# A change to a kernel

A Trainium2 kernel in raw Bass. Each change is traced through the code before it is run; then its result is given, and at the end why.

## The inputs

The reference program's inputs, by name, type and shape:

~~~text
x: float32 [128, 64, 256]
cond_2048: float32 [128, 512]
itok_S_0_1023: int32 [64]
mask_BxS_ik0: int32 [128, 64]
L0_cond_norm_scale: float32 [256]
L0_cond_norm_bias: float32 [256]
L0_cond_Wq: float32 [256, 256]
L0_cond_bq: float32 [256]
L0_cond_Wk: float32 [256, 256]
L0_cond_bk: float32 [256]
L0_cond_Wv: float32 [256, 256]
L0_cond_bv: float32 [256]
L0_cond_film_emb_W: float32 [512, 512]
L0_cond_film_emb_b: float32 [512]
L0_cond_film_norm_scale: float32 [256]
L0_cond_film_norm_bias: float32 [256]
L0_cond_film_out_W: float32 [256, 256]
L0_cond_film_out_b: float32 [256]
L1_cond_W_ada: float32 [512, 768]
L1_cond_b_ada: float32 [768]
L1_cond_gamma: float32 [256]
L1_cond_beta: float32 [256]
L1_cond_W_in: float32 [256, 1024]
L1_cond_conv_w: float32 [512, 1, 4]
L1_cond_conv_b: float32 [512]
L1_cond_W_xp: float32 [512, 96]
L1_cond_W_dt: float32 [64, 512]
L1_cond_b_dt: float32 [512]
L1_cond_A_log: float32 [512, 16]
L1_cond_D_param: float32 [512]
L1_cond_W_out: float32 [512, 256]
~~~

## The kernel

This version passes the check below. Parts that the changes do not touch are left out, as marked.

~~~python
from contextlib import ExitStack
import concourse.bass as bass
from concourse import mybir
ALU = mybir.AluOpType
ACT = mybir.ActivationFunctionType
AX = mybir.AxisListType
F32 = mybir.dt.float32
I32 = mybir.dt.int32
P = 128
BATCH, STEPS, D = 128, 64, 256
COND = 512
HEADS = 16
DH = D // HEADS
FB = D // P
TILES = BATCH * STEPS // P
SEQS = P // STEPS
DI, DS, DTR, TAPS = 512, 16, 64, 4
CB = DI // P
KC = COND // P
T = 4
# ... lines 21 to 29 stand in the diff
XRING = 4
def build(nc, x, cond, itok, mask, norm_scale, norm_bias, Wq, bq, Wk, bk, Wv, bv,
          film_W, film_b, film_norm_scale, film_norm_bias, film_out_W, film_out_b,
          W_ada, b_ada, gamma, beta, W_in, conv_w, conv_b, W_xp, W_dt, b_dt, A_log, D_param, W_out, out):
    x_tok = x.rearrange("b t f -> (b t) f")
    mask_flat = mask.rearrange("b t -> (b t)")
    resid = nc.dram_tensor("resid", (BATCH * STEPS, D), F32, kind="Internal").ap()
    normed = nc.dram_tensor("normed", (BATCH * STEPS, D), F32, kind="Internal").ap()
    ssm_out = nc.dram_tensor("ssm_out", (BATCH, STEPS, D), F32, kind="Internal").ap()
    resid_seq = resid.rearrange("(b t) f -> b t f", t=STEPS)
    normed_seq = normed.rearrange("(b t) f -> b t f", t=STEPS)
    with ExitStack() as ctx:
        def sem(name):
            return ctx.enter_context(nc.semaphore(name))
        def sb(name, shape, stack=ctx, dt=F32):
            return stack.enter_context(nc.sbuf_tensor(name, shape, dt))
        ident = sb("ident", [P, P])
        ones_row = sb("ones_row", [1, P])
        order = sb("order", [1, STEPS], dt=I32)
        w_in = sb("w_in", [P, FB, 2 * DI])
        w_xp = sb("w_xp", [P, CB, DTR + 2 * DS])
        w_dt = sb("w_dt", [DTR, DI])
        w_out = sb("w_out", [P, CB, D])
        d_diag = sb("d_diag", [P, CB, P])
        decay_rate = sb("decay_rate", [P, CB, DS])
        taps = sb("taps", [P, CB, TAPS])
        col = sb("col", [P, 32])
        conv_bias, dt_bias, d_col = (col[:, 4 * i:4 * i + 4] for i in range(3))
        ns_col, nb_col, bk_col, fns_col, fnb_col = (col[:, 12 + 2 * i:14 + 2 * i] for i in range(5))
        fb_col = col[:, 22:26]
        mod_scale = sb("mod_scale", [P, D])
        mod_shift = sb("mod_shift", [P, D])
        mod_gate = sb("mod_gate", [P, D])
# ... lines 63 to 99 left out
        kmax = sb("kmax", [P, FB * SEQS], attn_mem)
        ksum = sb("ksum", [P, FB * SEQS], attn_mem)
        krec = sb("krec", [P, FB * SEQS], attn_mem)
# ... lines 103 to 107 left out
        fth = sb("fth", [P, D], attn_mem)
        fs = sb("fs", [P, FB, P], attn_mem)
        x1 = sb("x1", [P, 2, D], attn_mem)
        xh = sb("xh", [P, 2, D], attn_mem)
# ... lines 112 to 130 stand in the diff
        fin_r = sb("fin_r", [P, 2, 8, D], end_mem)
        fin_y = sb("fin_y", [P, 2, 8, D], end_mem)
# ... lines 133 to 141 stand in the diff
        s_attn_w = sem("attention_weights_loaded")
        s_cond = sem("conditioning_loaded")
        s_ssm_w = sem("mamba_weights_loaded")
        s_pool = sem("pool_constants")
# ... lines 146 to 159 left out
        block = ctx.enter_context(nc.Block())
        def apart(eng):
            eng.sem_inc(s_apart, 1)
        def later(eng, s, tile, need=1):
            eng.wait_ge(s, tile + need)
        def reuse(eng, s, tile, slots):
            if not isinstance(tile, int) or tile >= slots:
                eng.wait_ge(s, tile + (1 - slots))
        def attention_iterations(eng, iteration):
            for j in range(4):
                iteration(j, j, [s for s in range(5) if j - s >= 0])
            with eng.Fori(4, TILES - 3, 4) as j0:
                for u in range(4):
                    iteration(j0 + u, u, [0, 1, 2, 3, 4])
            for j in range(TILES, TILES + 4):
                iteration(j, j % 4, [s for s in range(5) if j - s < TILES])
        s_xg = sem("rows_gathered")
        s_side_filled = sem("side_filled")
        s_side_moved = sem("side_moved")
        s_modulated = sem("modulated")
        s_carried = sem("conv_carry_copied")
        s_tap = sem("conv_taps_added")
        s_tap0 = sem("conv_first_tap")
        s_xtanh, s_xs = sem("x_tanh"), sem("xs_ready")
        s_ztanh, s_zs = sem("z_tanh"), sem("zs_ready")
        s_softexp, s_dt = sem("softplus_steps"), sem("dt_ready")
        s_dtxT = sem("dt_times_x")
        s_decay = sem("decay_ready")
# ... lines 188 to 195 stand in the diff
        s_zmul = sem("z_times_tanh")
        s_yo = sem("y_rows_ready")
        s_y_out = [sem(f"y_rows_stored{i}") for i in range(2)]
        s_prep = sem("mamba_constants")
        s_prep_a = sem("mamba_constants_scalar")
        s_fin_r = [sem(f"final_resid_loaded{i}") for i in range(2)]
# ... lines 202 to 240 stand in the diff
        def mamba_bodies(eng, body):
            body(-1, 1, False, False, True)
            body(0, 0, False, True, True)
            with eng.Fori(1, CHUNKS - 2, 2) as c0:
                for u in range(2):
                    body(c0 + u, (1 + u) % 2, True, True, True)
# ... lines 247 to 270 stand in the diff
                eng.wait_ge(s_xh_out[q], 16 * TILES // 2 + 16)
        FIN = 8
        def mamba_sync(sp):
            attention_over(sp)
            sp.wait_ge(s_step, 5)
            def gather(c):
                for t in range(T):
# ... lines 278 to 294 stand in the diff
                for u in range(2):
                    body(c0 + u, (1 + u) % 2, True, True, True)
            for c in range(CHUNKS - 3, CHUNKS + 1):
                body(c, c % 2, True, c < CHUNKS, c < CHUNKS - 1)
            for q in range(2):
                sp.wait_ge(s_y_out[q], 16 * CHUNKS + 16)
            def group(g, p):
                for t in range(FIN):
                    row = sp.value_load(order[0:1, bass.ds(g * FIN + t, 1)], min_val=0, max_val=STEPS - 1)
                    sp.dma_start(fin_y[:, p, t:t + 1, :], ssm_out[:, bass.ds(row, 1), :]).then_inc(s_fin_y[p], 16)
                sp.dma_start(fin_r[:, p, :, :], resid_seq[:, bass.ds(g * FIN, FIN), :]).then_inc(s_fin_r[p], 16)
            def store(g, p):
                sp.wait_ge(s_sum, g + 1)
                sp.dma_start(out[:, bass.ds(g * FIN, FIN), :], fin_r[:, p, :, :]).then_inc(s_out, 16)
# ... lines 309 to 313 left out
                    group(g + 1, (g + 1) % 2)
                store(g, g % 2)
            sp.wait_ge(s_out, 16 * (STEPS // FIN))
# ... lines 317 to 399 stand in the diff
                    for t in range(T):
                        mm = pe.transpose(side[:, t * P:(t + 1) * P], xg[:, t, k * P:(k + 1) * P], ident[:, :])
# ... lines 402 to 417 stand in the diff
                    mm = pe.matmul(side[:, :], w_dt[:, k * P:(k + 1) * P], dtrT[:, :], start=True, stop=True)
                elif kind == "x":
                    pe.wait_ge(s_dtxT, (c + 2) * CB)
                    for m in range(CB):
                        mm = pe.transpose(side[:, m * P:(m + 1) * P], tmp[:, m, k * P:(k + 1) * P], ident[:, :])
                if piece == pieces - 1:
                    mm.then_inc(s_side_filled, 1)
            def body(c, par, post, scan, pre):
                for i in range(ITEMS):
                    if i + 2 < ITEMS:
                        if scan:
# ... lines 429 to 436 stand in the diff
                    if i >= LAG and scan:
                        sum_state(c, i - LAG)
                    if i < LAG and post:
                        sum_state(c - 1, i - LAG + ITEMS)
            mamba_bodies(pe, body)
        def mamba_scalar(act):
            attention_over(act)
# ... lines 444 to 462 stand in the diff
                    ins = act.activation(raw[:, k, (TAPS - 1) * P:], side[:, :], ACT.Copy)
                elif kind == "dtr":
                    ins = act.activation(dtrT[:, :], side[0:DTR, :], ACT.Copy)
                elif kind == "bc":
# ... lines 467 to 523 stand in the diff
            ve.wait_ge(s_ssm_w, 16 * 6)
            ve.tensor_scalar(w_xp[:, :, 0:DTR], w_xp[:, :, 0:DTR], 0.5, None, ALU.mult).then_inc(s_step, 1)
            ve.tensor_scalar(w_xp[:, :, DTR:DTR + DS], w_xp[:, :, DTR:DTR + DS], 0.25, None, ALU.mult)\
                .then_inc(s_step, 1)
            ve.tensor_scalar(w_xp[:, :, DTR + DS:], w_xp[:, :, DTR + DS:], 0.5, None, ALU.mult).then_inc(s_step, 1)
            for m in range(CB):
                ve.tensor_scalar(d_diag[:, m, :], ident[:, :], d_col[:, m:m + 1], 0.5, ALU.mult, ALU.mult)\
                    .then_inc(s_step, 1)
            ve.wait_ge(s_prep_a, 1)
            ve.tensor_scalar(decay_rate[:, :, :], decay_rate[:, :, :], -1.0, None, ALU.mult).then_inc(s_step, 1)
            ve.memset(state[:, :, :], 0.0).then_inc(s_step, 1)
            ve.wait_ge(s_step, 19 + 9)
# ... lines 536 to 600 stand in the diff
            mamba_bodies(ve, body)
            for g in range(STEPS // FIN):
                p = g % 2
                ve.wait_ge(s_fin_r[p], 16 * (g // 2 + 1))
                ve.wait_ge(s_fin_y[p], 16 * FIN * (g // 2 + 1))
                ve.tensor_tensor(fin_r[:, p, :, :], fin_r[:, p, :, :], fin_y[:, p, :, :], ALU.add).then_inc(s_sum, 1)
        @block.sync
        def _(sp):
            with nc.allow_non_contiguous_dma(reason="short per-feature vectors"):
                for dst, src in ((ns_col, norm_scale), (nb_col, norm_bias), (bk_col, bk),
                                 (fns_col, film_norm_scale), (fnb_col, film_norm_bias), (fb_col, film_b),
                                 (conv_bias, conv_b), (dt_bias, b_dt), (d_col, D_param)):
# ... lines 613 to 617 left out
            sp.dma_start(gamma_bc[:, :], gamma.rearrange("(a n) -> a n", a=1).to_broadcast([P, D])).then_inc(s_cond, 16)
            sp.dma_start(beta_bc[:, :], beta.rearrange("(a n) -> a n", a=1).to_broadcast([P, D])).then_inc(s_cond, 16)
# ... lines 620 to 626 left out
            def iteration(j, u, stages):
                if 0 in stages:
                    reuse(sp, S["x1_ready"], j, XRING)
                    apart(sp)
                    sp.dma_start(xt[:, u, :], x_tok[bass.ts(j, P), :]).then_inc(s_x[u], 16)
# ... lines 632 to 636 left out
                if 4 in stages:
# ... lines 638 to 640 left out
                    sp.dma_start(resid[bass.ts(k, P), :], x1[:, p, :]).then_inc(s_x1_out[p], 16)
                    later(sp, S["xh_ready"], k)
                    apart(sp)
                    sp.dma_start(normed[bass.ts(k, P), :], xh[:, p, :]).then_inc(s_xh_out[p], 16)
                if isinstance(j, int) and j == 3:
# ... lines 646 to 648 left out
                    sp.dma_start(decay_rate[:, :, :], A_log.rearrange("(c p) n -> p c n", p=P)).then_inc(s_ssm_w, 16)
                    sp.dma_start(taps[:, :, :], conv_w.rearrange("(c p) o k -> p c (o k)", p=P)).then_inc(s_ssm_w, 16)
# ... lines 651 to 653 left out
        def _(gp):
            gp.memset(ident[:, :], 0.0).then_inc(s_pool, 1)
            gp.memset(head_mask[:, :, :], 1.0).then_inc(s_pool, 1)
            gp.memset(half_pow[:, :], -0.5).then_inc(s_pool, 1)
            gp.memset(ones_row[:, :], 1.0).then_inc(s_pool, 1)
            gp.wait_ge(s_pool, 4)
# ... lines 660 to 664 left out
            gp.wait_ge(s_pool, 6)
            gp.affine_select(out=hm, in_=hm, compare_op=ALU.is_ge, fill=0.0, base=DH - 1,
                             pattern=[[0, 4], [DH, P // DH], [0, DH]], channel_multiplier=-1).then_inc(s_pool, 1)
            gp.wait_ge(s_pool, 7)
# ... lines 669 to 686 left out
        def _(pe):
            pe.wait_ge(s_pool, 7)
            pe.wait_ge(s_ve, 1)
            for c in range(KC):
                mm = pe.transpose(bank[0][:, c * P:(c + 1) * P], cond_s[:, c * P:(c + 1) * P], ident[:, :])
            mm.then_inc(s_pe, 1)
            pe.wait_ge(s_ve, 2)
            pe.transpose(bank[1][:, 0:TILES], mask_f[:, :], ident[0:STEPS, 0:STEPS]).then_inc(s_pe, 1)
            pe.wait_ge(s_ae, 2)
            for m in range(4):
                for c in range(KC):
                    mm = pe.matmul(bank[2][:, m * P:(m + 1) * P], film_w[:, c, m * P:(m + 1) * P], cond_T[:, c, :],
                                   start=(c == 0), stop=(c == KC - 1))
            mm.then_inc(s_pe, 1)
            for dst, a, b in ((bank[3], 0, 2 * D), (bank[4], 2 * D, 3 * D)):
                pe.matmul(dst[:, 0:b - a], ones_row[:, :], b_mod[:, a:b], start=True, stop=False)
                for c in range(KC):
                    mm = pe.matmul(dst[:, 0:b - a], cond_T[:, c, :], ada_w[:, c, a:b], start=False,
# ... lines 705 to 708 left out
            def heads_product(p, q):
                rows = slice(q * STEPS, (q + 1) * STEPS)
                for h in range(FB):
                    mm = pe.matmul(b_at[:, (q * FB + h) * P:(q * FB + h + 1) * P], vt[rows, p, h * P:(h + 1) * P],
                                   kq[rows, p, h * P:(h + 1) * P], start=True, stop=True)
                return mm
            def iteration(j, u, stages):
# ... lines 716 to 722 left out
                if 1 in stages:
# ... lines 724 to 726 left out
                    for m in range(FB):
                        for c in range(FB):
                            mm = pe.matmul(b_kT[:, m * P:(m + 1) * P], w_k[:, c, m * P:(m + 1) * P],
# ... lines 730 to 734 left out
                if 1 in stages:
# ... lines 736 to 738 left out
                    for c in range(FB):
                        mm = pe.matmul(b_qvp[:, :], xnT[:, p1, c, :], w_qv[:, c, :], start=False, stop=(c == FB - 1))
                    mm.then_inc(S["qv_ready"], 1)
                if 2 in stages:
# ... lines 743 to 745 left out
                    for i in range(4):
                        q, h = i // FB, i % FB
                        mm = pe.matmul(b_y[q * STEPS:(q + 1) * STEPS, h * P:(h + 1) * P],
# ... lines 749 to 751 left out
                if 0 in stages:
                    later(pe, S["x_norm"], j)
                    reuse(pe, S["xnT_ready"], j, 1)
                    for c in range(FB):
                        mm = pe.transpose(b_xT[:, c * P:(c + 1) * P], xn[:, c * P:(c + 1) * P], ident[:, :])
# ... lines 757 to 823 left out
        def _(ve):
# ... lines 825 to 877 left out
            def iteration(j, u, stages):
# ... lines 879 to 888 left out
                if 3 in stages:
                    later(ve, S["ynT_ready"], j3)
                    reuse(ve, S["film_act"], j3, 1)
                    for c in range(FB):
                        for q in range(SEQS):
                            a = c * P + q * STEPS
                            ins = ve.tensor_scalar(fu[:, a:a + STEPS], b_ynT[:, a:a + STEPS],
                                                   film_s[:, c, bass.ds(j3 * SEQS + q, 1)],
                                                   film_t[:, c, bass.ds(j3 * SEQS + q, 1)], ALU.mult, ALU.add)
                    ins.then_inc(S["film_in"], 1)
                if 1 in stages:
# ... lines 900 to 902 left out
                    for c in range(FB):
                        ins = ve.scalar_tensor_tensor(kk[:, c * SEQS:(c + 1) * SEQS, :].rearrange("p a b -> p (a b)"),
                                                      b_kT[:, c * P:(c + 1) * P], bk_col[:, c:c + 1], mneg[:, p1, :],
                                                      ALU.add, ALU.add)
                    ins.then_inc(S["k_biased"], 1)
# ... lines 908 to 918 left out
                if 0 in stages:
                    later(ve, S["x_rstd"], j)
                    reuse(ve, S["xT_ready"], j, 1)
                    ve.tensor_scalar(xn[:, :], xt[:, u, :], mv[:, 0, p0, 0:1], rstd[:, 0, p0, 0:1],
                                     ALU.subtract, ALU.mult).then_inc(S["x_norm"], 1)
# ... lines 924 to 926 left out
                if 3 in stages:
                    later(ve, S["film_tanh"], j3)
                    reuse(ve, S["proj_ready"], j3, 1)
                    ve.scalar_tensor_tensor(fs[:, :, :].rearrange("p a b -> p (a b)"), fth[:, :], 1.0, fu[:, :],
                                            ALU.add, ALU.mult).then_inc(S["film_act"], 1)
# ... lines 932 to 947 left out
                if 1 in stages:
                    later(ve, S["k_exp"], j1)
                    ve.tensor_reduce(ksum[:, :], kk, AX.X, ALU.add).then_inc(S["k_sum"], 1)
# ... lines 951 to 960 left out
                if 2 in stages:
                    later(ve, S["y_rstd"], j2)
                    reuse(ve, S["ynT_ready"], j2, 1)
                    ve.tensor_scalar(yn[:, :], yt[:, :], mv[:, 1, p2, 0:1], rstd[:, 1, p2, 0:1],
                                     ALU.subtract, ALU.mult).then_inc(S["y_norm"], 1)
                if 3 in stages:
# ... lines 967 to 971 left out
                    norm(x1[:, p3, :], 2, p3, j3, "x1_stats", "x1_meanvar")
# ... lines 973 to 980 left out
_OUTS = [((BATCH, STEPS, D), 'float32')]
def kernel(**inputs):
    import numpy as _np
# ... lines 984 to 990 stand in the diff
        arrays[f"in_{name}_dram"] = a
        args.append(nc.dram_tensor(f"in_{name}_dram", a.shape, _mybir.dt.from_np(a.dtype), kind="ExternalInput").ap())
    for i, (shape, dtype) in enumerate(_OUTS):
        dt = _mybir.dt.from_np(_np.dtype(dtype))
        args.append(nc.dram_tensor(f"out_{i}_dram", shape, dt, kind="ExternalOutput").ap())
    build(nc, *args)
    r = _run(nc, [arrays], core_ids=[0])
    got = tuple(r.results[0][f"out_{i}_dram"] for i in range(len(_OUTS)))
    return got[0]
~~~

## The check

Each version is built for the chip and then run in the instruction-level simulator with its race detector on. The run must end, and the outputs must be finite and agree with the reference within bounds. A version can fail by a data race, a semaphore race, a deadlock, NaN or inf, wrong values, a read of memory that it has not written, or a refusal by the build. The simulator fills memory that was never written with NaN and refuses most reads of bytes that still belong to an earlier tile.

## Change 1, to the kernel above

~~~diff
--- before.py
+++ after.py
@@ -21,9 +21,12 @@
 CHUNKS = STEPS // T
 TOK = T * P
 ITEMS = DS * T
-PAIR = 2 * T
-DECAY_BANKS = 3
-ON_SCALAR = (3, 7, 11, 15)
+GROUP = 4
+HALF = T // 2
+BLOCK = GROUP * HALF
+BLOCKS = ITEMS // BLOCK
+HTOK = HALF * P
+DECAY_BANKS = 4
 RING = 8
 LAG = 5
 EPS = 1e-5
@@ -112,19 +115,19 @@
         attn_mem.close()
         ssm_mem = ExitStack()
         xg = sb("xg", [P, T, D], ssm_mem)
-        hT = sb("hT", [P, 2, FB, TOK], ssm_mem)
+        hT = sb("hT", [P, FB, TOK], ssm_mem)
         raw = sb("raw", [P, CB, (TAPS - 1) * P + TOK], ssm_mem)
-        xs = sb("xs", [P, CB, TOK], ssm_mem)
+        xs = sb("xs", [P, 2, CB, TOK], ssm_mem)
         tmp = sb("tmp", [P, CB, TOK], ssm_mem)
         dtrT = sb("dtrT", [DTR, TOK], ssm_mem)
         bc = sb("bc", [P, 2, T, 2 * DS], ssm_mem)
         dtT = sb("dtT", [P, 2, CB, TOK], ssm_mem)
         dtx = sb("dtx", [P, 2, T, DI], ssm_mem)
-        zs = sb("zs", [P, CB, TOK], ssm_mem)
-        decay = sb("decay", [P, 4, CB, TOK], ssm_mem)
+        zs = sb("zs", [P, 2, CB, TOK], ssm_mem)
+        decay = sb("decay", [P, 2, GROUP, CB, HTOK], ssm_mem)
         scaled = sb("scaled", [P, RING, DI], ssm_mem)
         state = sb("state", [P, DS, DI], ssm_mem)
-        fresh = sb("fresh", [P, 2, T - 1, DI], ssm_mem)
+        fresh = sb("fresh", [P, GROUP, DI], ssm_mem)
         yo = sb("yo", [P, 2, 2, D], ssm_mem)
         ssm_mem.close()
         end_mem = ExitStack()
@@ -133,9 +136,9 @@
         end_mem.close()
         bank = [ctx.enter_context(nc.psum_tensor(f"bank{i}", [P, 512], F32)) for i in range(8)]
         b_xT, b_qvp, b_kT, b_kq, b_at, b_y, b_ynT, b_fo_ps = bank
-        y_bank = bank[0:4]
-        dec_bank = bank[4:7]
-        side = bank[7]
+        y_bank = bank[0:HALF]
+        dec_bank = bank[2:2 + DECAY_BANKS]
+        side_bank = bank[6:8]
         s_x = [sem(f"x_loaded{i}") for i in range(XRING)]
         s_mk = [sem(f"mask_row_loaded{i}") for i in range(2)]
         s_cols = sem("columns_loaded")
@@ -188,8 +191,7 @@
         s_turned = sem("decay_turned")
         s_kept = sem("state_decayed")
         s_state = sem("state_updated")
-        s_scaled_p = sem("state_scaled_by_gpsimd")
-        s_scaled_a = sem("state_scaled_by_scalar")
+        s_scaled = sem("state_scaled")
         s_summed = sem("scaled_state_summed")
         s_skip = sem("skip_term_added")
         s_gated = sem("y_gated")
@@ -202,39 +204,42 @@
         s_fin_y = [sem(f"final_y_loaded{i}") for i in range(2)]
         s_sum = sem("final_sum")
         s_out = sem("out_stored")
-        JOBS = ("out0 h0 h1 out1 u0 u1 u2 u3 z0 z1 z2 z3 "
-                "dtr dt0 dt1 dt2 dt3 bc x0 x1 x2 x3").split()
-        SLOTS = dict(zip(JOBS, ((6, 7, 8), (10,), (12,), (14, 15, 16),
-                                (18, 19), (20, 21), (22, 23), (24, 25),
-                                (26, 27), (28, 29), (30, 31), (32, 33),
-                                (36, 37, 38, 39), (41,), (43,), (45,), (47,), (50, 51, 52, 53),
-                                (60,), (61,), (62,), (63,))))
-        TAP_SLOT = 20
+        JOBS = ("h0 h1 u0 u1 u2 u3 out1 z0 z1 z2 z3 "
+                "dtr dt0 dt1 dt2 dt3 bc out0 x0 x1 x2 x3").split()
+        SLOTS = dict(zip(JOBS, ((0,), (1,), (3, 4), (5, 6), (7, 8), (9, 10), (11, 12, 13),
+                                (14, 15), (16, 17), (18, 19), (20, 21),
+                                (22, 23, 24, 25), (27,), (29,), (31,), (33,), (35, 36, 37, 38),
+                                (42, 43, 44), (46,), (48,), (50,), (52,))))
+        TAP_SLOT = 6
         TAP_ORDER = [(m, w - m) for w in range(CB + TAPS - 2) for m in range(CB) if 0 <= w - m < TAPS - 1]
+        MODULATE, CARRY, SOFTPLUS, PRODUCT, GATES = 14, 26, 38, 39, 54
         def runs(job, post, scan, pre):
-            return post if job[:3] == "out" else scan if job[0] == "z" else pre
+            return post if job == "out1" else scan if job == "out0" else pre
         PRE = [job for job in JOBS if runs(job, False, False, True)]
         FIRST = [job for job in JOBS if runs(job, False, True, True)]
         LAST = [job for job in JOBS if runs(job, True, True, False)]
+        BEFORE = len(PRE) + len(FIRST) - len(JOBS)
         def product(c, job):
             if isinstance(c, int) and c == -1:
                 return PRE.index(job)
             if isinstance(c, int) and c == 0:
                 return len(PRE) + FIRST.index(job)
-            whole = len(PRE) + len(FIRST) - len(JOBS)
             if isinstance(c, int) and c == CHUNKS - 1:
-                return whole + c * len(JOBS) + LAST.index(job)
+                return BEFORE + c * len(JOBS) + LAST.index(job)
             if isinstance(c, int) and c == CHUNKS:
-                return whole + (c - 1) * len(JOBS) + len(LAST) + ("out0", "out1").index(job)
-            return c * len(JOBS) + (whole + JOBS.index(job))
+                return BEFORE + (c - 1) * len(JOBS) + len(LAST)
+            return c * len(JOBS) + (BEFORE + JOBS.index(job))
+        def side_of(c, job):
+            n = product(c, job)
+            return side_bank[(n if isinstance(n, int) else BEFORE + JOBS.index(job)) % 2]
         def filled(eng, c, job):
             eng.wait_ge(s_side_filled, product(c, job) + 1)
         def moved(eng, c, job):
             eng.wait_ge(s_side_moved, product(c, job) + 1)
         def side_free(eng, c, job):
             n = product(c, job)
-            if not isinstance(n, int) or n > 0:
-                eng.wait_ge(s_side_moved, n)
+            if not isinstance(n, int) or n > 1:
+                eng.wait_ge(s_side_moved, n - 1)
         def reached(eng, s, value):
             if not isinstance(value, int) or value > 0:
                 eng.wait_ge(s, value)
@@ -247,24 +252,12 @@
             body(CHUNKS - 1, 1, True, True, False)
             body(CHUNKS, 0, True, False, False)
         def item_of(i):
-            pair, w = i // PAIR, i % PAIR
-            return 2 * pair + w % 2, w // 2
-        ON_GPSIMD = [n for n in range(DS) if n not in ON_SCALAR]
+            block, k = i // BLOCK, i % BLOCK
+            return block % (DS // GROUP) * GROUP + k % GROUP, block // (DS // GROUP) * HALF + k // GROUP
         def index_of(n, t):
-            return n // 2 * PAIR + 2 * t + n % 2
-        def scalings(owners, i):
-            return sum(item_of(k)[0] in owners for k in range(i))
-        def scaled_item(eng, c, n, t):
-            owners, s = (ON_SCALAR, s_scaled_a) if n in ON_SCALAR else (ON_GPSIMD, s_scaled_p)
-            reached(eng, s, c * len(owners) * T + scalings(owners, index_of(n, t)) + 1)
-        def scaling(eng, c, par, i):
-            n, t = item_of(i)
-            if scalings(ON_SCALAR if n in ON_SCALAR else ON_GPSIMD, i) == 0:
-                moved(eng, c - 1, "bc")
-            eng.wait_ge(s_state, c * ITEMS + i + 1)
-            reached(eng, s_summed, c * ITEMS + i + 1 - RING)
-            h = state[:, n, :] if t == T - 1 else fresh[:, n % 2, t, :]
-            return scaled[:, i % RING, :], h, bc[:, par, t, DS + n:DS + n + 1]
+            return (t // HALF * (DS // GROUP) + n // GROUP) * BLOCK + t % HALF * GROUP + n % GROUP
+        def state_of(n, t):
+            return fresh[:, n % GROUP, :] if t % HALF == 0 else state[:, n, :]
         def attention_over(eng):
             for q in range(2):
                 eng.wait_ge(s_x1_out[q], 16 * TILES // 2 + 16)
@@ -278,17 +271,19 @@
                     row = sp.value_load(order[0:1, bass.ds(c * T + t, 1)], min_val=0, max_val=STEPS - 1)
                     sp.dma_start(xg[:, t:t + 1, :], normed_seq[:, bass.ds(row, 1), :]).then_inc(s_xg, 16)
             gather(0)
+            def store_rows(c, q):
+                sp.wait_ge(s_yo, c * 2 + q + 1)
+                apart(sp)
+                sp.dma_start(ssm_out[:, bass.ds(c * T + 2 * q, 2), :], yo[:, q, :, :]).then_inc(s_y_out[q], 16)
             def body(c, par, post, scan, pre):
-                if post:
-                    for q in range(2):
-                        sp.wait_ge(s_yo, (c - 1) * 2 + q + 1)
-                        apart(sp)
-                        sp.dma_start(ssm_out[:, bass.ds((c - 1) * T + 2 * q, 2), :], yo[:, q, :, :])\
-                            .then_inc(s_y_out[q], 16)
                 if pre and not (isinstance(c, int) and c + 2 >= CHUNKS):
                     filled(sp, c, "h1")
                     apart(sp)
                     gather(c + 2)
+                if post:
+                    store_rows(c - 1, 1)
+                if scan:
+                    store_rows(c, 0)
             body(-1, 1, False, False, True)
             body(0, 0, False, True, True)
             with sp.Fori(1, CHUNKS - 4, 2) as c0:
@@ -317,83 +312,106 @@
         def mamba_gpsimd(gp):
             attention_over(gp)
             gp.memset(raw[:, :, 0:(TAPS - 1) * P], 0.0).then_inc(s_carried, 1)
+            def modulate(c, step):
+                if step == 0:
+                    gp.wait_ge(s_xg, (c + 1) * 16 * T)
+                    gp.tensor_tensor(xg[:, :, :], xg[:, :, :], mod_scale[:, None, :].to_broadcast([P, T, D]),
+                                     ALU.mult).then_inc(s_modulated, 1)
+                else:
+                    gp.wait_ge(s_modulated, c * 2 + 1)
+                    gp.tensor_tensor(xg[:, :, :], xg[:, :, :], mod_shift[:, None, :].to_broadcast([P, T, D]),
+                                     ALU.add).then_inc(s_modulated, 1)
+            def scale_state(c, par, i):
+                n, t = item_of(i)
+                if i == 0:
+                    moved(gp, c - 1, "bc")
+                gp.wait_ge(s_state, c * ITEMS + i + 1)
+                reached(gp, s_summed, c * ITEMS + i + 1 - RING)
+                apart(gp)
+                gp.tensor_scalar(scaled[:, i % RING, :], state_of(n, t), bc[:, par, t, DS + n:DS + n + 1], 1.0,
+                                 ALU.mult, ALU.mult).then_inc(s_scaled, 1)
             def body(c, par, post, scan, pre):
                 for i in range(ITEMS):
-                    if scan and item_of(i)[0] in ON_GPSIMD:
-                        out_, h, coef = scaling(gp, c, par, i)
-                        apart(gp)
-                        gp.tensor_scalar(out_, h, coef, 1.0, ALU.mult, ALU.mult).then_inc(s_scaled_p, 1)
-                    if pre and i == 2:
-                        gp.wait_ge(s_xg, (c + 2) * 16 * T)
-                        gp.tensor_tensor(xg[:, :, :], xg[:, :, :], mod_scale[:, None, :].to_broadcast([P, T, D]),
-                                         ALU.mult).then_inc(s_modulated, 1)
-                    if pre and i == 4:
-                        gp.wait_ge(s_modulated, (c + 1) * 2 + 1)
-                        gp.tensor_tensor(xg[:, :, :], xg[:, :, :], mod_shift[:, None, :].to_broadcast([P, T, D]),
-                                         ALU.add).then_inc(s_modulated, 1)
-                    if pre and i == 6 and not (isinstance(c, int) and c == -1):
-                        gp.wait_ge(s_tap, (c + 1) * 3 * CB)
+                    if scan:
+                        scale_state(c, par, i)
+                    if pre and i in (MODULATE, MODULATE + 2) and not (isinstance(c, int) and c + 2 >= CHUNKS):
+                        modulate(c + 2, (i - MODULATE) // 2)
+                    if pre and i == CARRY:
+                        gp.wait_ge(s_tap, (c + 2) * 3 * CB)
                         apart(gp)
                         gp.tensor_copy(raw[:, :, 0:(TAPS - 1) * P], raw[:, :, TOK:TOK + (TAPS - 1) * P])\
                             .then_inc(s_carried, 1)
-                    if scan and 37 <= i < 37 + CB:
-                        m = i - 37
-                        if m == 0:
-                            gp.wait_ge(s_ztanh, c + 1)
-                        gp.tensor_tensor(tmp[:, m, :], tmp[:, m, :], zs[:, m, :], ALU.mult).then_inc(s_zmul, 1)
-                    if scan and 37 + CB <= i < 37 + 2 * CB:
-                        m = i - 37 - CB
-                        gp.wait_ge(s_zmul, c * CB + m + 1)
-                        gp.tensor_tensor(zs[:, m, :], zs[:, m, :], tmp[:, m, :], ALU.add).then_inc(s_zs, 1)
-                    if pre and 57 <= i < 57 + CB:
-                        m = i - 57
+                    if pre and PRODUCT <= i < PRODUCT + CB:
+                        m = i - PRODUCT
                         gp.wait_ge(s_dt, (c + 1) * CB + m + 1)
-                        gp.wait_ge(s_xs, (c + 1) * CB + m + 1)
-                        gp.tensor_tensor(tmp[:, m, :], dtT[:, 1 - par, m, :], xs[:, m, :], ALU.mult)\
+                        gp.tensor_tensor(tmp[:, m, :], dtT[:, 1 - par, m, :], xs[:, 1 - par, m, :], ALU.mult)\
                             .then_inc(s_dtxT, 1)
-            mamba_bodies(gp, body)
+                    if pre and GATES <= i < GATES + 2 * CB:
+                        m = (i - GATES) // 2
+                        if i == GATES:
+                            gp.wait_ge(s_ztanh, c + 2)
+                        if (i - GATES) % 2 == 0:
+                            gp.tensor_tensor(tmp[:, m, :], tmp[:, m, :], zs[:, 1 - par, m, :], ALU.mult)\
+                                .then_inc(s_zmul, 1)
+                        else:
+                            gp.wait_ge(s_zmul, (c + 1) * CB + m + 1)
+                            gp.tensor_tensor(zs[:, 1 - par, m, :], zs[:, 1 - par, m, :], tmp[:, m, :], ALU.add)\
+                                .then_inc(s_zs, 1)
+            modulate(0, 0)
+            modulate(0, 1)
+            body(-1, 1, False, False, True)
+            body(0, 0, False, True, True)
+            with gp.Fori(1, CHUNKS - 4, 2) as c0:
+                for u in range(2):
+                    body(c0 + u, (1 + u) % 2, True, True, True)
+            for c in range(CHUNKS - 3, CHUNKS + 1):
+                body(c, c % 2, True, c < CHUNKS, c < CHUNKS - 1)
         def mamba_tensor(pe):
             attention_over(pe)
             pe.wait_ge(s_prep, 1)
             def turn_decay(c, i):
                 n, t = item_of(i)
-                pe.wait_ge(s_decay, c * ITEMS + n * CB + CB)
-                before = {0: -1, 1: -3, 2: -2}.get(i, i - DECAY_BANKS)
-                reached(pe, s_state, c * ITEMS + before + 1)
+                pe.wait_ge(s_decay, (c * BLOCKS + i // BLOCK) * GROUP * CB + n % GROUP * CB + CB)
+                reached(pe, s_state, c * ITEMS + i + 1 - DECAY_BANKS)
                 for m in range(CB):
                     mm = pe.transpose(dec_bank[i % DECAY_BANKS][:, m * P:(m + 1) * P],
-                                      decay[:, n % 4, m, t * P:(t + 1) * P], ident[:, :])
+                                      decay[:, i // BLOCK % 2, n % GROUP, m, t % HALF * P:(t % HALF + 1) * P],
+                                      ident[:, :])
                 mm.then_inc(s_turned, 1)
             def sum_state(c, i):
                 n, t = item_of(i)
-                scaled_item(pe, c, n, t)
+                pe.wait_ge(s_scaled, c * ITEMS + i + 1)
                 for m in range(CB):
-                    mm = pe.matmul(y_bank[t][:, m * P:(m + 1) * P], scaled[:, i % RING, m * P:(m + 1) * P], ident[:, :],
-                                   is_transpose=True, start=False, stop=(n == DS - 1), skip_group_check=True)
+                    mm = pe.matmul(y_bank[t % HALF][:, m * P:(m + 1) * P], scaled[:, i % RING, m * P:(m + 1) * P],
+                                   ident[:, :], is_transpose=True, start=False, stop=(n == DS - 1),
+                                   skip_group_check=True)
                 mm.then_inc(s_summed, 1)
-            def skip_term(c, t):
+            def skip_term(c, par, t):
                 if t == 0:
                     pe.wait_ge(s_xs, (c + 1) * CB)
-                reached(pe, s_gated, (c - 1) * T + t + 1)
+                reached(pe, s_gated, c * T + t - HALF + 1)
                 for m in range(CB):
-                    mm = pe.matmul(y_bank[t][:, m * P:(m + 1) * P], d_diag[:, m, :], xs[:, m, t * P:(t + 1) * P],
+                    mm = pe.matmul(y_bank[t % HALF][:, m * P:(m + 1) * P], d_diag[:, m, :],
+                                   xs[:, par, m, t * P:(t + 1) * P],
                                    start=(m == 0), stop=False, skip_group_check=True)
                 mm.then_inc(s_skip, 1)
             def fill(c, par, job, piece):
                 pieces = len(SLOTS[job])
+                side = side_of(c, job)
                 if piece == 0:
                     side_free(pe, c, job)
                 kind, k = (job[:-1], int(job[-1])) if job[-1].isdigit() else (job, 0)
                 if kind == "out":
+                    of, z = (c, par) if k == 0 else (c - 1, 1 - par)
                     if piece == 0:
-                        pe.wait_ge(s_gated, (c - 1) * T + 2 * k + 2)
+                        pe.wait_ge(s_gated, of * T + 2 * k + 2)
                     both = [(q, m) for q in range(2) for m in range(CB)]
                     for q, m in both[piece * 3:piece * 3 + 3]:
                         t = 2 * k + q
-                        mm = pe.matmul(side[:, q * D:(q + 1) * D], zs[:, m, t * P:(t + 1) * P], w_out[:, m, :],
+                        mm = pe.matmul(side[:, q * D:(q + 1) * D], zs[:, z, m, t * P:(t + 1) * P], w_out[:, m, :],
                                        start=(m == 0), stop=(m == CB - 1))
                 elif kind == "z":
-                    mm = pe.matmul(side[:, :], w_in[:, piece, DI + k * P:DI + (k + 1) * P], hT[:, par, piece, :],
+                    mm = pe.matmul(side[:, :], w_in[:, piece, DI + k * P:DI + (k + 1) * P], hT[:, piece, :],
                                    start=(piece == 0), stop=(piece == FB - 1))
                 elif kind == "h":
                     pe.wait_ge(s_modulated, (c + 2) * 2)
@@ -402,16 +420,16 @@
                 elif kind == "u":
                     if piece == 0:
                         moved(pe, c, "h1")
-                    mm = pe.matmul(side[:, :], w_in[:, piece, k * P:(k + 1) * P], hT[:, 1 - par, piece, :],
+                    mm = pe.matmul(side[:, :], w_in[:, piece, k * P:(k + 1) * P], hT[:, piece, :],
                                    start=(piece == 0), stop=(piece == FB - 1))
                 elif kind == "dtr":
                     pe.wait_ge(s_xs, (c + 1) * CB + piece + 1)
-                    mm = pe.matmul(side[0:DTR, :], w_xp[:, piece, 0:DTR], xs[:, piece, :],
+                    mm = pe.matmul(side[0:DTR, :], w_xp[:, piece, 0:DTR], xs[:, 1 - par, piece, :],
                                    start=(piece == 0), stop=(piece == CB - 1))
                 elif kind == "bc":
                     t = piece
                     for m in range(CB):
-                        mm = pe.matmul(side[:, t * 2 * DS:(t + 1) * 2 * DS], xs[:, m, t * P:(t + 1) * P],
+                        mm = pe.matmul(side[:, t * 2 * DS:(t + 1) * 2 * DS], xs[:, 1 - par, m, t * P:(t + 1) * P],
                                        w_xp[:, m, DTR:DTR + 2 * DS], start=(m == 0), stop=(m == CB - 1))
                 elif kind == "dt":
                     moved(pe, c, "dtr")
@@ -429,8 +447,8 @@
                             turn_decay(c, i + 2)
                     elif pre:
                         turn_decay(c + 1, i + 2 - ITEMS)
-                    if scan and i in [LAG - 1 + 2 * t for t in range(T)]:
-                        skip_term(c, (i - LAG + 1) // 2)
+                    if scan and i in [index_of(0, t) + LAG - 1 for t in range(T)]:
+                        skip_term(c, par, [index_of(0, t) + LAG - 1 for t in range(T)].index(i))
                     for job in JOBS:
                         if i in SLOTS[job] and runs(job, post, scan, pre):
                             fill(c, par, job, SLOTS[job].index(i))
@@ -444,19 +462,21 @@
             act.wait_ge(s_ssm_w, 16 * 6)
             act.activation(decay_rate[:, :, :], decay_rate[:, :, :], ACT.Exp).then_inc(s_prep_a, 1)
             act.wait_ge(s_prep, 1)
-            def make_decay(c, par, n, m):
-                reached(act, s_turned, c * ITEMS + (n // 2 - 2) * PAIR + PAIR - 1 + n % 2)
-                if n == 0:
+            def make_decay(c, par, block, e):
+                half, n, m = block // (DS // GROUP), block % (DS // GROUP) * GROUP + e // CB, e % CB
+                reached(act, s_turned, c * ITEMS + (block - 2) * BLOCK + GROUP + e // CB + 1)
+                if block == 0 and e < CB:
                     act.wait_ge(s_dt, c * CB + m + 1)
-                act.activation(decay[:, n % 4, m, :], dtT[:, par, m, :], ACT.Exp, scale=decay_rate[:, m, n:n + 1])\
-                    .then_inc(s_decay, 1)
+                act.activation(decay[:, block % 2, e // CB, m, :], dtT[:, par, m, half * HTOK:(half + 1) * HTOK],
+                               ACT.Exp, scale=decay_rate[:, m, n:n + 1]).then_inc(s_decay, 1)
             def move(c, par, job):
                 filled(act, c, job)
+                side = side_of(c, job)
                 kind, k = (job[:-1], int(job[-1])) if job[-1].isdigit() else (job, 0)
                 if kind == "z":
-                    ins = act.activation(zs[:, k, :], side[:, :], ACT.Copy)
+                    ins = act.activation(zs[:, 1 - par, k, :], side[:, :], ACT.Copy)
                 elif kind == "h":
-                    ins = act.activation(hT[:, 1 - par, k, :], side[:, :], ACT.Copy)
+                    ins = act.activation(hT[:, k, :], side[:, :], ACT.Copy)
                 elif kind == "u":
                     if k == 0:
                         act.wait_ge(s_carried, c + 2)
@@ -467,57 +487,46 @@
                     ins = act.activation(bc[:, 1 - par, :, :].rearrange("p a b -> p (a b)"),
                                          side[:, 0:T * 2 * DS], ACT.Copy)
                 elif kind == "dt":
-                    ins = act.activation(dtT[:, 1 - par, k, :], side[:, :], ACT.Identity, bias=dt_bias[:, k:k + 1])
+                    act.activation(dtT[:, 1 - par, k, :], side[:, :], ACT.Identity, bias=dt_bias[:, k:k + 1])
+                    act.wait_ge(s_xs, (c + 1) * CB + k + 1)
+                    ins = act.activation(tmp[:, k, :], side[:, :], ACT.Abs, bias=dt_bias[:, k:k + 1])
                 elif kind == "x":
                     ins = act.activation(dtx[:, 1 - par, k, :], side[:, :], ACT.Copy)
                 ins.then_inc(s_side_moved, 1)
                 if kind == "u":
                     moved(act, c, job)
                     if k == 0:
-                        reached(act, s_skip, (c + 1) * T)
-                    act.activation(xs[:, k, :], raw[:, k, (TAPS - 1) * P:], ACT.Identity,
+                        reached(act, s_skip, c * T)
+                    act.activation(xs[:, 1 - par, k, :], raw[:, k, (TAPS - 1) * P:], ACT.Identity,
                                    scale=taps[:, k, TAPS - 1:TAPS], bias=conv_bias[:, k:k + 1]).then_inc(s_tap0, 1)
+                if kind == "dt":
+                    moved(act, c, job)
+                    act.activation(tmp[:, k, :], tmp[:, k, :], ACT.Exp, scale=-1.0).then_inc(s_softexp, 1)
             flat = tmp[:, :, :].rearrange("p a b -> p (a b)")
-            def scale_item(c, par, i):
-                out_, h, coef = scaling(act, c, par, i)
-                act.activation(out_, h, ACT.Copy, scale=coef).then_inc(s_scaled_a, 1)
             def body(c, par, post, scan, pre):
                 for i in range(ITEMS):
-                    n, m = 2 * (i // PAIR + 1) + (i % PAIR) // CB, i % CB
-                    if n < DS:
-                        if scan:
-                            make_decay(c, par, n, m)
-                    elif pre:
-                        make_decay(c + 1, 1 - par, n - DS, m)
+                    for e in (2 * (i % BLOCK), 2 * (i % BLOCK) + 1):
+                        if i // BLOCK + 1 < BLOCKS:
+                            if scan:
+                                make_decay(c, par, i // BLOCK + 1, e)
+                        elif pre:
+                            make_decay(c + 1, 1 - par, 0, e)
                     for job in JOBS:
-                        if min(SLOTS[job][-1] + 1, ITEMS - 1) == i and job[:3] != "out" and runs(job, post, scan, pre):
+                        if SLOTS[job][-1] + 1 == i and job[:3] != "out" and runs(job, post, scan, pre):
                             move(c, par, job)
-                    if scan and i >= 2 and item_of(i - 2)[0] in ON_SCALAR:
-                        scale_item(c, par, i - 2)
                     if pre and i in [TAP_SLOT + 6 + 2 * m for m in range(CB)]:
                         m = (i - TAP_SLOT - 6) // 2
                         act.wait_ge(s_tap, (c + 1) * len(TAP_ORDER) + TAP_ORDER.index((m, TAPS - 2)) + 1)
-                        act.activation(tmp[:, m, :], xs[:, m, :], ACT.Tanh, scale=0.5).then_inc(s_xtanh, 1)
-                    if scan and i == 36:
-                        moved(act, c, "z3")
-                        if pre:
-                            act.wait_ge(s_xs, (c + 2) * CB)
-                        act.activation(flat, zs[:, :, :].rearrange("p a b -> p (a b)"), ACT.Tanh, scale=0.5)\
+                        if m == 0:
+                            reached(act, s_zs, (c + 1) * CB)
+                        act.activation(tmp[:, m, :], xs[:, 1 - par, m, :], ACT.Tanh, scale=0.5).then_inc(s_xtanh, 1)
+                    if pre and i == SLOTS["dt3"][-1] + 2:
+                        act.wait_ge(s_softexp, (c + 1) * (CB + 1) + CB)
+                        act.activation(flat, flat, ACT.Ln, bias=1.0).then_inc(s_softexp, 1)
+                    if pre and i == SLOTS["x3"][-1] + 1:
+                        moved(act, c, "x3")
+                        act.activation(flat, zs[:, 1 - par, :, :].rearrange("p a b -> p (a b)"), ACT.Tanh, scale=0.5)\
                             .then_inc(s_ztanh, 1)
-                    if pre and i == 49:
-                        v = dtT[:, 1 - par, :, :].rearrange("p a b -> p (a b)")
-                        moved(act, c, "dt3")
-                        act.wait_ge(s_xs, (c + 2) * CB)
-                        reached(act, s_zs, (c + 1) * CB)
-                        act.activation(flat, v, ACT.Abs).then_inc(s_softexp, 1)
-                        act.wait_ge(s_softexp, (c + 1) * 3 + 1)
-                        act.activation(flat, flat, ACT.Exp, scale=-1.0).then_inc(s_softexp, 1)
-                        act.wait_ge(s_softexp, (c + 1) * 3 + 2)
-                        act.activation(flat, flat, ACT.Ln, bias=1.0).then_inc(s_softexp, 1)
-                if scan:
-                    for i in (ITEMS - 2, ITEMS - 1):
-                        if item_of(i)[0] in ON_SCALAR:
-                            scale_item(c, par, i)
             mamba_bodies(act, body)
         def mamba_vector(ve):
             attention_over(ve)
@@ -536,65 +545,67 @@
             ve.sem_inc(s_prep, 1)
             def keep_state(c, i):
                 n, t = item_of(i)
-                h = state[:, n, :] if t == 0 else fresh[:, n % 2, t - 1, :]
+                h = state[:, n, :] if t % HALF == 0 else fresh[:, n % GROUP, :]
                 ve.wait_ge(s_turned, c * ITEMS + i + 1)
-                reached(ve, s_state, c * ITEMS + i - 1)
+                reached(ve, s_state, c * ITEMS + i + 1 - GROUP)
                 ve.tensor_tensor(dec_bank[i % DECAY_BANKS][:, :], dec_bank[i % DECAY_BANKS][:, :], h, ALU.mult)\
                     .then_inc(s_kept, 1)
             def feed_state(c, par, i):
                 n, t = item_of(i)
-                h = state[:, n, :] if t == T - 1 else fresh[:, n % 2, t, :]
-                if i < PAIR and i % 2 == 0:
+                if n == 0:
                     moved(ve, c - 1, f"x{t}")
                 ve.wait_ge(s_kept, c * ITEMS + i + 1)
-                if t < T - 1 and n >= 2:
-                    scaled_item(ve, c, n - 2, t)
-                elif not (isinstance(c, int) and c == 0):
-                    scaled_item(ve, c - 1, n if t == T - 1 else n + DS - 2, t)
-                ve.scalar_tensor_tensor(h, dtx[:, par, t, :], bc[:, par, t, n:n + 1], dec_bank[i % DECAY_BANKS][:, :],
-                                        ALU.mult, ALU.add).then_inc(s_state, 1)
-            def gate(c, t):
+                reached(ve, s_scaled, c * ITEMS + i + 1 - (BLOCK if t % HALF == 0 else ITEMS // 2))
+                ve.scalar_tensor_tensor(state_of(n, t), dtx[:, par, t, :], bc[:, par, t, n:n + 1],
+                                        dec_bank[i % DECAY_BANKS][:, :], ALU.mult, ALU.add).then_inc(s_state, 1)
+            def gate(c, par, t):
                 if t == 0:
-                    ve.wait_ge(s_zs, c * CB)
-                ve.wait_ge(s_summed, (c - 1) * ITEMS + index_of(DS - 1, t) + 1)
-                z = zs[:, :, t * P:(t + 1) * P]
-                ve.tensor_tensor(z, y_bank[t][:, :].rearrange("p (a b) -> p a b", b=P), z, ALU.mult)\
+                    ve.wait_ge(s_zs, (c + 1) * CB)
+                ve.wait_ge(s_summed, c * ITEMS + index_of(DS - 1, t) + 1)
+                z = zs[:, par, :, t * P:(t + 1) * P]
+                ve.tensor_tensor(z, y_bank[t % HALF][:, :].rearrange("p (a b) -> p a b", b=P), z, ALU.mult)\
                     .then_inc(s_gated, 1)
-            def rows(c, q):
-                filled(ve, c, f"out{q}")
-                ve.wait_ge(s_y_out[q], c * 16)
-                ve.tensor_tensor(yo[:, q, :, :], side[:, :].rearrange("p (a b) -> p a b", b=D),
+            def rows(c, of, q):
+                job = f"out{q}"
+                filled(ve, c, job)
+                ve.wait_ge(s_y_out[q], of * 16 + 16)
+                ve.tensor_tensor(yo[:, q, :, :], side_of(c, job)[:, :].rearrange("p (a b) -> p a b", b=D),
                                  mod_gate[:, None, :].to_broadcast([P, 2, D]), ALU.mult).then_inc(s_side_moved, 1)
-                moved(ve, c, f"out{q}")
+                moved(ve, c, job)
                 ve.sem_inc(s_yo, 1)
             def body(c, par, post, scan, pre):
                 for i in range(0, ITEMS, 2):
                     if scan:
                         keep_state(c, i)
                         keep_state(c, i + 1)
-                    if post and 2 <= i < 2 + 2 * T:
-                        gate(c, i // 2 - 1)
+                    for t in range(T):
+                        if post and t >= HALF and i == index_of(0, t) + 2 - ITEMS // 2:
+                            gate(c - 1, 1 - par, t)
+                        if scan and t < HALF and i == index_of(0, t) + 2 + ITEMS // 2:
+                            gate(c, par, t)
                     if scan:
                         feed_state(c, par, i)
                         feed_state(c, par, i + 1)
-                    if post and i == 8:
-                        rows(c, 0)
-                    if post and i == 18:
-                        rows(c, 1)
+                    if post and i == 16:
+                        rows(c, c - 1, 1)
+                    if scan and i == 46:
+                        rows(c, c, 0)
                     for at, (m, k) in enumerate(TAP_ORDER):
                         if pre and i == TAP_SLOT + 2 * (m + k):
                             ve.wait_ge(s_tap0, (c + 1) * CB + m + 1)
                             if k:
                                 ve.wait_ge(s_tap, (c + 1) * len(TAP_ORDER) + TAP_ORDER.index((m, k - 1)) + 1)
-                            ve.scalar_tensor_tensor(xs[:, m, :], raw[:, m, k * P:k * P + TOK], taps[:, m, k:k + 1],
-                                                    xs[:, m, :], ALU.mult, ALU.add).then_inc(s_tap, 1)
+                            ve.scalar_tensor_tensor(xs[:, 1 - par, m, :], raw[:, m, k * P:k * P + TOK],
+                                                    taps[:, m, k:k + 1], xs[:, 1 - par, m, :],
+                                                    ALU.mult, ALU.add).then_inc(s_tap, 1)
                     if pre and TAP_SLOT + 8 <= i < TAP_SLOT + 8 + 2 * CB:
                         m = (i - TAP_SLOT - 8) // 2
                         ve.wait_ge(s_xtanh, (c + 1) * CB + m + 1)
-                        ve.scalar_tensor_tensor(xs[:, m, :], tmp[:, m, :], 1.0, xs[:, m, :], ALU.add, ALU.mult)\
+                        ve.scalar_tensor_tensor(xs[:, 1 - par, m, :], tmp[:, m, :], 1.0, xs[:, 1 - par, m, :],
+                                                ALU.add, ALU.mult)\
                             .then_inc(s_xs, 1)
-                    if pre and i == 56:
-                        ve.wait_ge(s_softexp, (c + 2) * 3)
+                    if pre and i == SOFTPLUS:
+                        ve.wait_ge(s_softexp, (c + 2) * (CB + 1))
                         for m in range(CB):
                             v = dtT[:, 1 - par, m, :]
                             ve.scalar_tensor_tensor(v, v, 0.0, tmp[:, m, :], ALU.max, ALU.add).then_inc(s_dt, 1)
@@ -984,7 +995,7 @@
     import concourse.bacc as _bacc
     from concourse import mybir as _mybir
     from concourse.bass_utils import run_bass_kernel_spmd as _run
-    nc = _bacc.Bacc("TRN2", target_bir_lowering=False, num_devices=1)
+    nc = _bacc.Bacc("TRN2", target_bir_lowering=False, num_devices=1, dynamic_dma_scratch_size=8192)
     arrays, args = {}, []
     for name in _INS:
         a = _np.ascontiguousarray(inputs[name])
~~~

### Trace

**Step 1. Hunks in order.**
- Constants: GROUP=4, HALF=2, BLOCK=8, BLOCKS=8, HTOK=256, DECAY_BANKS=4.
- SBUF: `hT` single; `xs` and `zs` double; `decay` [P,2,4,4,256]; `fresh` [P,4,512].
- PSUM: `y_bank` is banks 0-1, `dec_bank` is 2-5, `side_bank` is 6-7.
- `s_scaled` replaces two semaphores.
- JOBS, SLOTS, `product`, `side_of`; `side_free` now waits for `n - 1`.
- `item_of`, `index_of`, `state_of` are new.
- Sync: `store_rows`, gather before stores.
- GpSimd: all scaling, `modulate`, carry at 26, product at 39, gates at 54.
- PE: decay turns, sums, skips, fills on two side banks.
- Scalar: `make_decay` per block, Abs/Exp within the dt move, Ln, z tanh.
- Vector: `keep_state`, `feed_state`, `gate`, `rows` with new times.
- Build: `dynamic_dma_scratch_size=8192`.

**Step 2. Space.** `ssm_mem` in bytes per partition: xg 4096, hT 4096, raw 14336, xs 16384, tmp 8192, dtrT 2048, bc 1024, dtT 16384, dtx 16384, zs 16384, decay 32768, scaled 16384, state 32768, fresh 8192, yo 4096. The sum is 193536. The old sum is 185344, so growth is 8192. The printed persistent tensors add 22720, giving 216256. Against 229376 - 8192, less small reserves, about 221,000, about 4,750 bytes remain. The old version had about 212,800 less 208064, also about 4,750. Unprinted tensors are unchanged, so the margin is equal if the scratch argument frees its difference.

**Step 3. Item order.** Item 0 is (n0,t0), item 4 is (n0,t1), item 8 is (n4,t0), item 32 is (n0,t2), item 63 is (n15,t3). `index_of` inverts this. Even t reads `state` and writes `fresh[n%4]`; odd t does the reverse. `keep_state` waits for state i-4, exactly the item that made `fresh`. `feed_state` waits for scaled i-8 on an even t (same `fresh` slot) and i-32 on an odd t (same `state[n]`). `s_kept` covers the Vector reader. Both reuse distances are right.

**Step 4. Decay banks and decay ring.** `turn_decay` of item i waits for state i-4, the last reader of `dec_bank[i % 4]`. `make_decay` for block b waits for turned `(b-2)*8 + 4 + e//4 + 1`, the odd-t item that last read that row. For b=2, e=0 that is 5, item 4, correct. The PE wait on `s_decay` is `(c*8 + block)*16 + ...`, sixteen increments per block. It matches.

**Step 5. Y banks.** `skip_term` is at slots 4, 8, 36, 40. For t=2 it waits for gated c*4+1; `gate(c,0)` runs at Vector i=34 and waits for summed 28 (item 27, PE slot 32). For t=0 of the next chunk it waits for c*4-1, which `gate(c-1,2)` supplies at i=2 after item 59 at slot 0. Item 63 is summed at slot 4, after the new skip of t=0, but it uses bank 1. The skip into bank 1 is at slot 8 and waits for the gate at i=6. No cycle is found here.

**Step 6. Start and xs/tmp chain.** `modulate(0,...)` precedes body(-1), and h0 waits for `s_modulated` 2. Carry: memset makes 1, body(-1) makes 2, body(0) waits for 2. `xs[1-par]` waits for `s_skip` c*4. Tanh into `tmp` waits for `s_zs` (c+1)*4, the previous gates. Softplus has five increments per chunk; Ln waits for 5(c+1)+4 and Vector for 5(c+2). The z tanh waits for x3 to be moved, so PE has read `tmp`. `rows` waits for `of*16 + 16`, equal to the old `c * 16` with c = of+1. The final `16 * CHUNKS + 16` agrees with that offset.

**Step 7. Product numbering.** JOBS has 22 entries, PRE 20, FIRST 21, LAST 2, so BEFORE=19. `product(1,"h0")` = 41 = 20+21. Since 22 is even, the parity used in the loop is right. Slots ascend in JOBS order.

**Step 8. Does `s_side_moved` still name a particular move?** It is incremented by Scalar (`ins.then_inc(s_side_moved, 1)`) and by Vector in `rows`. Formerly every fill waited for all n earlier moves, so one move was outstanding at a time. Now `if not isinstance(n, int) or n > 1: eng.wait_ge(s_side_moved, n - 1)` allows two.

In body(0), bc is product 35, out0 36, x0 37, x1 38. PE fills out0 into `side_bank[0]` at slots 42-44. At slot 46 it fills x0 into `side_bank[1]`, waiting only for 36, which moves 0..35 meet. Scalar at slot 47 does `filled` for x0, copies, and increments to 37. PE at slot 48 fills x1 into `side_bank[0]` after waiting for 37. That wait is meant to say that out0 was moved, but x0's increment also meets it.

**Step 9. Is Scalar's x0 move ordered after Vector's out0 move by anything else?** Scalar's decay calls at i=47 need turned 40 only. x0's fill needs `s_dtxT` from GpSimd. PE slot 48 first turns item 50, which needs state of item 46. Vector at i=46 issues `feed_state` 46, `feed_state` 47 and only then `rows(c, c, 0)`. State 46 therefore does not imply `rows`. The engines run independently and synchronize only through semaphores, as the Trainium skill's architecture overview states. Nothing closes this.

**Step 10. Same shape for out1.** Relative positions are out1 6, z0 7, z1 8. z0 is moved by Scalar at slot 16, and out1 by Vector at i=16 after feeds 16 and 17. z1 at PE slot 16 waits for relative count 7, in out1's bank. PE there needs state 14 only. The ambiguity recurs in every chunk from 1, and in it PE may overwrite the bank before Vector reads it.

**Step 11. Weighing.** No refusal, cycle or unwritten read is found. The unordered increments of `s_side_moved` are met first at chunk 0, out0 against x0. They are present on every schedule by structure. The overwriting of the side bank is its consequence and depends on timing. The forecast is a semaphore race on `s_side_moved`.

Verdict before the run: it fails with a semaphore race (chance of passing: 6 in 100).

### Result

The version failed with a semaphore race.

~~~text
SemaphoreRace: DVE (I-11226) waits for semaphore $169 side_moved >= 37, which can be met by Activation (I-8823) (incremented it to 36), DVE (I-11224) (incremented it to 37) and also by Activation (I-8823) (incremented it to 36), Activation (I-8857) (incremented it to 38): on hardware the wait may pass after either.
~~~

## Trying a fix

Steps 8 and 9 found this. `DVE (I-11224)` is Vector's out0 move, counted as 37; `Activation (I-8857)` is Scalar's x0 move, which can arrive as 37 instead. Vector's wait in `rows` for `side_moved >= 37` therefore names neither. Step 10's out1 and z0 need the same cure.

~~~diff
--- before.py
+++ after.py
@@ -472,4 +472,5 @@
             def move(c, par, job):
                 filled(act, c, job)
+                reached(act, s_side_moved, product(c, job))
                 side = side_of(c, job)
                 kind, k = (job[:-1], int(job[-1])) if job[-1].isdigit() else (job, 0)
@@ -569,4 +570,5 @@
                 job = f"out{q}"
                 filled(ve, c, job)
+                reached(ve, s_side_moved, product(c, job))
                 ve.wait_ge(s_y_out[q], of * 16 + 16)
                 ve.tensor_tensor(yo[:, q, :, :], side_of(c, job)[:, :].rearrange("p (a b) -> p a b", b=D),
~~~

Every move now waits for all moves numbered before it, so increments of `s_side_moved` follow product order and `n - 1` proves that the bank's last product was moved. Both side banks stay in use. The new risk is a cycle: Scalar at slots 16 and 47 waits for `rows` at Vector 16 and 46, which need only earlier decays and moves, so none appears. A race hidden behind the first is the larger risk. Chance of passing: 80 in 100.

The patched version passed the check.

The run confirms the cure, though neither new wait was tested alone and the patched version was not run on a chip. It adds more order than needed: Scalar's x0 copy now waits for Vector's out0 move from the other bank. It gives up that overlap of moves and keeps both side banks. The wait in `rows` also orders bc before out0 and u3 before out1. The second already held, because Vector waits for `s_tap0` of u3 before it reaches out1. The forecast's "need only earlier decays and moves" is false: `feed_state` also needs `s_scaled`, and `rows` needs `s_y_out`.

## Why change 1 failed

The rule behind the message: an increment that a wait does not count, but that can meet it in place of one it counts, must be ordered after that wait, or after the increments that the wait counted. The rule holds for the mover's own wait on its result, `moved(ve, c, job)`, as much as for a fill's wait. In the kernel before the change, `eng.wait_ge(s_side_moved, n)` held each fill until all earlier moves were done, so one move at a time could be outstanding.

A chip would be harmed too (not run): `ve.sem_inc(s_yo, 1)` could fire before `yo` is written, so the store could take old rows. PE's x1 fill could also write the bank while Vector reads it, which the Trainium skill's PSUM page describes as a collision with wrong data.

The trace in hindsight. The forecast before the first run was right, and steps 8 and 9 decided it. They followed PE's wait for 37 at x1, while the message names Vector's own wait for 37 in `rows`. The cause is the same.

Step 10 is false in "recurs in every chunk from 1": `z` jobs run only with `pre`, so out1 against z0 recurs in chunks 1 to 14. The patched version lacks this second ambiguity: Scalar's z0 move waits until out1's move is counted.

Step 1 calls `item_of` and `index_of` new, but the diff rewrites them; of the three only `state_of` is new.

Step 2's space result rested on left-out tensors and on a guess about the scratch argument. The build did produce a program. The patched version's pass supports steps 3 to 7 in the simulator.

To carry over. When a single buffer becomes two and the reuse wait drops from `n` to `n - 1`, check whether different engines increment the one counter. If they do, and nothing else orders the increments, two outstanding moves can meet each other's waits, including the mover's own wait on its result.
